# A change to a kernel

A Trainium2 kernel in raw Bass. Each change is traced through the code before it is run; then its result is given, and at the end why.

## The kernel

This version passes the check below. Parts that the changes do not touch are left out, as marked.

~~~python
from contextlib import ExitStack
import concourse.bass as bass
from concourse import mybir
ALU = mybir.AluOpType
ACT = mybir.ActivationFunctionType
F32 = mybir.dt.float32
BF16 = mybir.dt.bfloat16
I32 = mybir.dt.int32
AX_X = mybir.AxisListType.X
ds = bass.ds
P = 128
UNROLL = 4
BY_DMA = (2, 1)
BY_PE = tuple(UNROLL - n for n in BY_DMA)
SUM_BANKS = 2
RUN = 5
def build_gnn(nc, x, src, dst, edge_type, edge_weight, rel, msg_w, msg_b, upd_w, upd_b, gate_w, gate_b, out):
    N, C = x.shape
    H = C // 2
    E = src.shape[0]
    R = rel.shape[0]
    NB = -(-N // P)
    NBX = NB + 1
    LAST = N - (NB - 1) * P
    ER = max(d for d in range(1, P + 1) if E % d == 0)
    EC = E // ER
    T = -(-((E + NB * (P - 1)) // P) // (2 * UNROLL)) * 2 * UNROLL
    G = T // UNROLL
    PAIRS = G // 2
    RT = max(d for d in range(1, P + 1) if R % d == 0)
    RK = R // RT
    W0 = H + 2
    W1 = C + 2
    SPAN = RUN * P
    assert -(-(E + NB * (SPAN - 1)) // SPAN) <= G and E + SPAN <= T * P
    STEPS = -(-E // SPAN)
    FAR = float(2 * NBX * P)
    DST_ACT = NB - NB // 2
    SRC_ACT = NB // 2 + 1
    EPS = 1e-5
    B4 = 4
    CB = C // B4
    BN = max(d for d in range(1, 2 * UNROLL) if NB % d == 0)
    BATCHES = NB // BN
    BN_C = BN * C
    PIECES = [(0, UNROLL), (UNROLL, BN)]
    assert UNROLL < BN <= 7 and BATCHES % 2 and BATCHES > 3
    NCUM = NBX + 3
    FB = 5
    assert EC % FB == 0 and C == 2 * P
    rec_dram = nc.dram_tensor("edge_records", [E + P, 4], F32).ap()
    row_dram = nc.dram_tensor("rows_by_source", [T * P, W0], F32).ap()
    h_dram = nc.dram_tensor("scaled_nodes", [NB * P, W1], F32).ap()
    r_dram = nc.dram_tensor("gated_relations", [R, W1], F32).ap()
    x_halves = x.rearrange("n (h c) -> (n h) c", h=2)
    with ExitStack() as ctx:
        def sb(name, shape, dt):
            return ctx.enter_context(nc.sbuf_tensor(name, shape, dt))
        def sem(name):
            return ctx.enter_context(nc.semaphore(name))
        bank = [ctx.enter_context(nc.psum_tensor(f"bank{k}", [P, 512], F32)) for k in range(8)]
# ... lines 62 to 133 left out
        gate = sb("gate", [P, RK], F32)
        bias_col = sb("bias_col", [P, 2], F32)
        ring = sb("ring", [P, 2 * UNROLL * W1 * 2], F32)
        hg = [ring[:, q * UNROLL * W1:(q + 1) * UNROLL * W1] for q in range(2)]
        rg = [ring[:, (2 + q) * UNROLL * W1:(3 + q) * UNROLL * W1] for q in range(2)]
        xg = [ring[:, q * UNROLL * H:(q + 1) * UNROLL * H] for q in range(2)]
        xs = [ring[:, (2 * H + q * W0) * UNROLL:(2 * H + (q + 1) * W0) * UNROLL] for q in range(2)]
        RING_USED = 2 * (H + W0) * UNROLL
        out_rows = [ring[:, RING_USED + q * UNROLL * W0:RING_USED + (q + 1) * UNROLL * W0] for q in range(2)]
        run_rows = [ring[:, RING_USED + q * RUN * W0:RING_USED + (q + 1) * RUN * W0] for q in range(2)]
        RING_USED += 2 * RUN * W0
        gate_wb, bias_raw = (ring[:, RING_USED + k * C:RING_USED + (k + 1) * C] for k in range(2))
        run_base = ring[:, RING_USED + 2 * C:RING_USED + 2 * C + G]
        assert RING_USED + 2 * C + G <= 4 * UNROLL * W1
        onehot = [sb(f"onehot{q}", [P, UNROLL * P], BF16) for q in range(2)]
# ... lines 149 to 156 left out
        block_onehot = [sb(f"block_onehot{q}", [P, UNROLL * NBX], BF16) for q in range(2)]
        position = sb("position", [P, UNROLL], F32)
        ranked_sb = sb("ranked_sb", [P, UNROLL * NBX], F32)
        gather_idx = [sb(f"gather_idx{q}", [P, UNROLL], I32) for q in range(2)]
        type_idx = [sb(f"type_idx{q}", [P, UNROLL], I32) for q in range(2)]
        type_col = [sb(f"type_col{q}", [P, BY_PE[q]], F32) for q in range(2)]
        scatter_idx = [sb(f"scatter_idx{q}", [P, UNROLL], I32) for q in range(2)]
        type_onehot = [rg[q][0:RT, BY_DMA[q] * W1:BY_DMA[q] * W1 + RK * BY_PE[q] * P // 2].bitcast(BF16) for q in range(2)]
        assert RK * P // 2 <= W1
        types_bf = onehot[0]
        type_bank = bank[SUM_BANKS]
        row_bank = [[bank[SUM_BANKS + 1 + BY_PE[0] * q + t] for t in range(BY_PE[q])] for q in range(2)]
        product = [sb(f"product{q}", [P, UNROLL * W1], F32) for q in range(2)]
# ... lines 170 to 187 left out
        row_out_bank = [bank[2 + q] for q in range(2)]
# ... lines 189 to 219 left out
        ones_set = sem("ones_set")
# ... lines 221 to 254 left out
        position_ready = sem("position_ready")
        scatter_idx_ready = sem("scatter_idx_ready")
        onehot_turned_done = sem("onehot_turned_done")
        onehot_turned_copied = sem("onehot_turned_copied")
        rows_done = sem("rows_done")
        rows_ready = sem("rows_ready")
        rows_stored = [sem(f"rows_stored{q}") for q in range(2)]
        idx_ready = sem("idx_ready")
        weight0_ready = sem("weight0_ready")
        x_gathered = [sem(f"x_gathered{q}") for q in range(2)]
        x_scaled = sem("x_scaled")
        local0_ready = sem("local0_ready")
        onehot0_ready = sem("onehot0_ready")
# ... lines 268 to 321 left out
        out_stored = [sem(f"out_stored{q}") for q in range(2)]
        def blocks_of(ap, width, first, n):
            return ap.rearrange("(b p) c -> p b c", p=P)[:, ds(first, n), 0:width]
        def tiles(ap, n):
            return ap.rearrange("p (s c) -> p s c", s=n)
        def columns(engine, table, first, n, most):
            _, values = nc.values_load_multi_w_load_instructions(
                table[0:1, ds(first, n)], engines=(engine,), min_val=0, max_val=most,
                skip_runtime_bounds_check_because="the tables hold only what most allows")
            return values
        GATHERED = [16 * (UNROLL + BY_DMA[q]) for q in range(2)]
        block = ctx.enter_context(nc.Block())
        @block.sync
        def _(sp):
            def as_rows(a):
                return a.rearrange("(p c) -> p c", p=ER)
# ... lines 338 to 346 left out
            def blocks(w):
                return [[w[0], w[1], w[2], w[3]], [w[1], w[0], w[3], w[2]],
                        [w[2], w[3], w[0], w[1]], [w[3], w[2], w[1], w[0]]]
            for m, w in enumerate((msg_w, upd_w)):
                for o, line in enumerate(blocks(w)):
                    for c, piece in enumerate(line):
                        p0, c0 = (o % 2) * CB, (2 * m + o // 2) * C + c * CB
                        sp.dma_start(w_nat[p0:p0 + CB, c0:c0 + CB], piece).then_inc(weights_in, 16)
            sp.dma_start(tiles(rel_sb[0:RT, :], RK), rel.rearrange("(k p) c -> p k c", p=RT)).then_inc(weights_in, 16)
            sp.dma_start(gate_wb[:, :], gate_w.broadcast_to([P, C])).then_inc(weights_in, 16)
            sp.dma_start(gate_bb[:, :], gate_b.rearrange("(a b) -> a b", b=1).broadcast_to([P, 1])).then_inc(weights_in, 16)
# ... lines 358 to 370 left out
            sp.wait_ge(rel_ready, 1)
            sp.dma_start(r_dram.rearrange("(k p) c -> p k c", p=RT), tiles(rel_out[0:RT, :], RK)).then_inc(rel_stored, 16)
            def load_run(i, q):
                off = sp.value_load(run_offset[0:1, ds(i * 2 + q, 1)], min_val=0, max_val=E)
                sp.dma_start(run_rows[q], row_dram[ds(off, SPAN), :].rearrange("(p j) c -> p (j c)", j=RUN)
                             ).then_inc(run_in[q], 16)
            sp.wait_ge(run_tables_ready, 2)
            for q in range(2):
                sp.wait_ge(rows_stored[q], 16 * UNROLL * PAIRS)
            load_run(0, 0)
            load_run(0, 1)
            with sp.Fori(1, PAIRS) as i:
                for q in range(2):
                    sp.wait_ge(run_summed, i * 2 + (q + 1))
                    load_run(i, q)
            def store_h(g):
                for h, (first, end) in enumerate(PIECES):
                    sp.wait_ge(h_built, g * 2 + (h + 5))
                    sp.dma_start(blocks_of(h_dram, W1, g * BN + first, end - first),
                                 tiles(h_rows[h][:, 0:(end - first) * W1], end - first)).then_inc(h_stored[h], 16)
            with sp.Fori(0, BATCHES) as g:
                store_h(g)
            def store_out(g, q):
                sp.wait_ge(out_built, g + 1)
                sp.dma_start(blocks_of(out[0:(NB - 1) * P, :], C, g * BN, BN), tiles(y_out[q], BN)).then_inc(out_stored[q], 16)
            with sp.Fori(0, (BATCHES - 1) // 2) as i:
                for q in range(2):
# ... lines 398 to 400 left out
            sp.dma_start(blocks_of(out[0:(NB - 1) * P, :], C, NB - BN, BN - 1),
                         tiles(y_out[0][:, 0:(BN - 1) * C], BN - 1)).then_inc(out_stored[0], 16)
            sp.wait_ge(out_stored[0], 16 * ((BATCHES + 1) // 2 + 1))
            sp.wait_ge(out_stored[1], 16 * (BATCHES // 2))
        @block.gpsimd
        def _(pool):
# ... lines 407 to 451 left out
            pool.wait_ge(pad_stored, 16)
            pool.sem_inc(rec_ready, 1)
            pool.wait_ge(tables_ready, 3)
            pool.memset(src_sum, 0.0).then_inc(src_sum_zero, 1)
            pool.wait_ge(src_counted, 1)
            pool.memset(acc0[:, :], 0.0).then_inc(acc0_zero, 1)
            pool.wait_ge(ones_set, 4)
            def scatter_rows(n, q):
                pool.wait_ge(scatter_idx_ready, n)
                pool.wait_ge(key_ready, n)
                pool.wait_ge(rows_ready, n + 2)
                pool.sem_inc(wait_holder, 1)
                for s in range(UNROLL):
                    pool.indirect_dma_start(row_dram, bass.IndirectOffsetOnAxis(ap=scatter_idx[q][:, s:s + 1], axis=0),
                                            out_rows[q][:, s * W0:(s + 1) * W0], None).then_inc(rows_stored[q], 16)
            with pool.Fori(0, PAIRS) as i:
                for q in range(2):
                    scatter_rows(i * 2 + (q + 1), q)
            def gather_rows(n, q):
                pool.wait_ge(idx_ready, n)
                pool.wait_ge(x_scaled, n)
                pool.sem_inc(wait_holder, 1)
                for s in range(UNROLL):
                    pool.indirect_dma_start(xg[q][:, s * H:(s + 1) * H], None, x_halves,
                                            bass.IndirectOffsetOnAxis(ap=gather_idx[q][:, s:s + 1], axis=0)
                                            ).then_inc(x_gathered[q], 16)
# ... lines 478 to 484 left out
            pool.wait_ge(run_added, G + 2)
            pool.dma_start(tiles(rel_rest, RK), r_dram.rearrange("(k p) c -> p k c", p=RT)).then_inc(rel_loaded, 16)
            pool.wait_ge(rel_loaded, 16)
            for k in range(3):
# ... lines 489 to 510 left out
        def _(act):
# ... lines 512 to 522 left out
            def rec_col(i, q, f):
                return records[:, ds(i * (8 * UNROLL) + 4 * UNROLL * q, 4 * UNROLL)].rearrange(
                    "p (s f) -> p s f", f=4)[:, :, f]
            def indices0(i, q, peel=False):
                if not peel:
                    act.wait_ge(x_gathered[q], i * (16 * UNROLL))
                act.activation(gather_idx[q][:, :], rec_col(i, q, 1), ACT.Copy, scale=2.0, bias=1.0).then_inc(idx_ready, 1)
            def columns0(i, q):
                act.wait_ge(rec_in, i * (32 * UNROLL) + 32 * UNROLL)
                act.copy(src_int[q][:, :], rec_col(i, q, 1)).then_inc(src_int_ready, 1)
                act.wait_ge(rows_ready, i * 2 + (q + 1))
                act.copy(weight[q][:, :], rec_col(i, q, 2)).then_inc(weight_ready, 1)
            def copy_turned_onehot(n, q):
                act.wait_ge(onehot_turned_done, n)
                act.copy(onehot_turned[q][:, :], onehot_turned_bank[q]).then_inc(onehot_turned_copied, 1)
            def weigh_rows(i, q, peel=False):
                n = i * 2 + (q + 1)
                act.wait_ge(weight_ready, n)
                act.wait_ge(rows_done, n)
                if not peel:
                    act.wait_ge(rows_stored[q], i * (16 * UNROLL))
                for s in range(UNROLL):
                    scaled = act.mul(out_rows[q][:, s * W0:s * W0 + H], row_out_bank[q][:, s * P:s * P + H],
                                     weight[q][:, s:s + 1])
                scaled.then_inc(rows_ready, 1)
            def forward(i, q, peel=False, last=False):
                if not (last and q):
                    following = (i, 1) if q == 0 else (i + 1, 0)
                    columns0(*following)
                    copy_turned_onehot(i * 2 + (q + 2), 1 - q)
                weigh_rows(i, q, peel)
            act.sem_inc(rows_ready, 2)
            act.sem_inc(x_scaled, 2)
            columns0(0, 0)
            for q in range(2):
                indices0(0, q, peel=True)
            copy_turned_onehot(1, 0)
            for q in range(2):
                forward(0, q, peel=True)
            act.wait_ge(gate_lin, RK + 1)
            act.activation(gate[0:RT, :], gate_z[0:RT, :], ACT.Sigmoid, bias=gate_bb[0:RT, :]).then_inc(gate_ready, 1)
            with act.Fori(1, PAIRS - 1) as i:
                for q in range(2):
                    forward(i, q)
            for q in range(2):
                forward(PAIRS - 1, q, last=True)
            def backward(i, q, last=False):
                n = i * 2 + (q + 1)
                act.wait_ge(x_scaled, n)
                act.copy(weight[q][:, :], rec_col(i, q, 2)).then_inc(weight_ready, 1)
                act.wait_ge(weight_ready, n + G)
                act.wait_ge(x_gathered[q], i * (16 * UNROLL) + 16 * UNROLL)
                act.wait_ge(summed, n)
                for s in range(UNROLL):
                    scaled = act.mul(xs[q][:, s * W0:s * W0 + H], xg[q][:, s * H:(s + 1) * H], weight[q][:, s:s + 1])
                scaled.then_inc(x_scaled, 1)
                if not last:
                    indices0(i + 1, q)
# ... lines 581 to 587 left out
            for m in range(2):
                for o, c in ((0, 3), (1, 2), (2, 3)):
                    p0, c0 = (o % 2) * CB, (2 * m + o // 2) * C + c * CB
                    act.mul(w_nat[p0:p0 + CB, c0:c0 + CB], w_nat[p0:p0 + CB, c0:c0 + CB], -1.0).then_inc(negated, 1)
            for k in range(2):
                act.wait_ge(folded, 1 + k)
# ... lines 594 to 604 left out
            def node_roots(q, n):
                act.wait_ge(eps_added, n)
                act.activation(roots[q][:, :], under_root[q][:, :], ACT.Sqrt).then_inc(roots_ready, 1)
            def scaled_rows(i, g, q, first):
                act.wait_ge(x1_ready, g + 1)
                for h, (j0, end) in enumerate(PIECES):
# ... lines 611 to 618 left out
                    act.copy(tiles(h_rows[h][:, 0:(end - j0) * W1], end - j0)[:, :, C:C + 2],
                             tiles(rroots[q][:, 2 * j0:2 * end], end - j0)).then_inc(h_built, 1)
            node_roots(0, 1)
            scaled_rows(0, 0, 0, True)
# ... lines 623 to 629 left out
            scaled_rows((BATCHES - 1) // 2, BATCHES - 1, 0, False)
            def type_columns(i, q, peel):
                if not peel:
                    act.wait_ge(types_spread, i * 2 + (q - 1))
                act.copy(type_col[q][:, :], rec_col(i, q, 3)[:, BY_DMA[q]:UNROLL]).then_inc(type_col_ready, 1)
            def copy_types(q, n, peel):
                act.wait_ge(types_spread, n)
                if not peel:
                    act.wait_ge(type_onehot_ready, n - 1)
                act.activation(types_bf[:, 0:BY_PE[q] * P], type_bank[:, 0:BY_PE[q] * P], ACT.Copy, scale=1.0, bias=-float(R // 2)
                               ).then_inc(types_copied, 1)
            def indices1(i, q, peel):
                if not peel:
                    act.wait_ge(rows_gathered[q], i * GATHERED[q])
                act.copy(gather_idx[q][:, :], rec_col(i, q, 1))
                act.copy(type_idx[q][:, :], rec_col(i, q, 3)).then_inc(idx1_ready, 1)
# ... lines 646 to 656 left out
            def stage(b, p):
                act.copy(staged[p], acc1[:, ds(b * W1, C)]).then_inc(staged_ready, 1)
            def copy_turned(b, p):
                act.wait_ge(turned_done, b + 1)
                act.copy(turned[p], turned_bank[:, 0:C]).then_inc(turned_copied, 1)
            def root(q, n):
                act.wait_ge(eps1_added, n)
                act.activation(roots[q][:, 0:BN], under_root[q][:, 0:BN], ACT.Sqrt).then_inc(std_ready, 1)
            def turn_batch(i, q, last=False):
                for j in range(BN):
                    b = i * (2 * BN) + (q * BN + j)
                    p = (q * BN + j) % 2
                    copy_turned(b, p)
                    if not last or j < BN - 2:
                        stage(b + 2, p)
# ... lines 672 to 686 left out
        def _(dve):
            count = [0]
            def link(ins):
                count[0] += 1
                ins.then_inc(prep, 1)
                dve.wait_ge(prep, count[0])
# ... lines 693 to 749 left out
            TH = T // 2
# ... lines 751 to 783 left out
            for b in range(1, SRC_ACT):
                link(dve.tensor_scalar(src_count_junk, src_block_bf, float(b), 0.0, ALU.is_lt, ALU.add,
                                       accum_out=cum_src[0:ER, b:b + 1]))
            dve.wait_ge(counted_act, NB - DST_ACT + NB - SRC_ACT)
            dve.tensor_scalar(cum_src[0:ER, SRC_ACT:NB], cum_src_act[0:ER, SRC_ACT:NB], float(EC), 0.5, ALU.add,
                              ALU.mult).then_inc(src_counted, 1)
            for q in range(2):
                dve.memset(tiles(out_rows[q], UNROLL)[:, :, H:H + 1], 1.0).then_inc(ones_set, 1)
                dve.memset(tiles(xs[q], UNROLL)[:, :, H:H + 1], 1.0).then_inc(ones_set, 1)
            def field(i, q, f):
                return records[:, ds(i * (8 * UNROLL) + 4 * UNROLL * q, 4 * UNROLL)].rearrange(
                    "p (s f) -> p s f", f=4)[:, :, f]
            def bcast(ap, n=P):
                return ap.unsqueeze(2).broadcast_to([P, ap.shape[1], n])
            def every(ap, n=UNROLL):
                return ap.unsqueeze(1).broadcast_to([P, n, ap.shape[1]])
            def keys(i, q):
                n = i * 2 + (q + 1)
                dve.wait_ge(rec_in, i * (32 * UNROLL) + 32 * UNROLL)
                dve.tensor_tensor(local[q][:, :], field(i, q, 0),
                                  tile_base[:, ds(i * (2 * UNROLL) + q * UNROLL, UNROLL)],
                                  ALU.subtract).then_inc(local_ready, 1)
                dve.wait_ge(local_ready, n)
                dve.tensor_scalar(not_neg[:, :], local[q][:, :], 0.0, None, ALU.is_ge).then_inc(not_neg_ready, 1)
                dve.wait_ge(src_int_ready, n)
                dve.tensor_scalar(src_block[:, :], src_int[q][:, :], P.bit_length() - 1, None,
                                  ALU.arith_shift_right).then_inc(src_block_ready, 1)
                dve.tensor_tensor(tiles(onehot[q][:, :], UNROLL), every(iota_free[:, :]), bcast(local[q][:, :]),
                                  ALU.is_equal).then_inc(onehot_ready, 1)
                dve.wait_ge(not_neg_ready, n)
                dve.scalar_tensor_tensor(out=valid[q][:, :], in0=local[q][:, :], scalar=float(P), in1=not_neg[:, :],
                                         op0=ALU.is_lt, op1=ALU.mult).then_inc(valid_ready, 1)
                dve.wait_ge(src_block_ready, n)
                dve.wait_ge(valid_ready, n)
                dve.scalar_tensor_tensor(out=block_rel[:, :], in0=src_block[:, :], scalar=float(NB), in1=valid[q][:, :],
                                         op0=ALU.subtract, op1=ALU.mult).then_inc(block_rel_ready, 1)
            def source_blocks(q, n):
                dve.wait_ge(block_rel_ready, n)
                dve.tensor_tensor(tiles(block_onehot[q][:, :], UNROLL), every(iota_block[:, :]), bcast(block_rel[:, :], NBX),
                                  ALU.is_equal).then_inc(block_onehot_ready, 1)
            def source_keys(i, q, peel=False):
                if not peel:
                    dve.wait_ge(rows_stored[q], i * (16 * UNROLL))
                dve.scalar_tensor_tensor(out=tiles(out_rows[q], UNROLL)[:, :, H + 1], in0=field(i, q, 1), scalar=FAR,
                                         in1=valid[q][:, :], op0=ALU.subtract, op1=ALU.mult).then_inc(key_ready, 1)
            def positions(q, n):
                dve.wait_ge(ranked, n)
                dve.tensor_tensor(ranked_sb[:, :], rank_bank[:, 0:UNROLL * NBX], block_onehot[q][:, :],
                                  ALU.mult).then_inc(ranked_copied, 1)
                dve.wait_ge(ranked_copied, n)
                dve.tensor_reduce(position[:, :], tiles(ranked_sb[:, :], UNROLL), AX_X, ALU.add).then_inc(position_ready, 1)
                dve.wait_ge(position_ready, n)
                dve.tensor_copy(scatter_idx[q][:, :], position[:, :]).then_inc(scatter_idx_ready, 1)
            def forward(i, q, last=False, peel=False):
                n = i * 2 + (q + 1)
                following = None if last and q else (i, 1) if q == 0 else (i + 1, 0)
                if following:
                    keys(*following)
                positions(q, n)
                if following:
                    source_blocks(1 - q, n + 1)
                    source_keys(*following, peel=peel and q == 0)
            keys(0, 0)
            source_blocks(0, 1)
            source_keys(0, 0, peel=True)
            for q in range(2):
                forward(0, q, peel=True)
            dve.wait_ge(prep_pe, 6)
            link(dve.tensor_copy(runs[0:NBX, 0:2], bank[5][0:NBX, 0:2]))
            link(dve.tensor_tensor(runs[0:NBX, 2:3], runs[0:NBX, 1:2], runs[0:NBX, 0:1], ALU.subtract))
            link(dve.tensor_scalar(runs[0:NBX, 2:3], runs[0:NBX, 2:3], -0.5, 1.0 / SPAN, ALU.add, ALU.mult))
            dve.tensor_scalar(run_below, iota_t[0:NBX, 0:STEPS], runs[0:NBX, 2:3], 0.0, ALU.is_lt, ALU.add,
                              accum_out=runs[0:NBX, 3:4]).then_inc(run_counted, 1)
# ... lines 857 to 880 left out
            dve.wait_ge(gate_lin, RK)
            dve.tensor_reduce(gate_z[0:RT, :], tiles(rel_out[0:RT, :], RK), AX_X, ALU.add).then_inc(gate_lin, 1)
            dve.wait_ge(gate_ready, 1)
            for k in range(RK):
                link(dve.tensor_scalar(rel_out[0:RT, k * W1:k * W1 + C], rel_sb[0:RT, k * C:(k + 1) * C],
                                       gate[0:RT, k:k + 1], None, ALU.mult))
            dve.tensor_copy(tiles(rel_out[0:RT, :], RK)[:, :, C:C + 1].rearrange("p k a -> p (k a)"),
                            gate[0:RT, :]).then_inc(rel_ready, 1)
            link(dve.tensor_copy(upd_bias[:, :].rearrange("p (c b) -> p b c", b=B4),
                                 bias_raw[:, :].rearrange("p (b c) -> p b c", b=B4)))
            with dve.Fori(1, PAIRS - 1) as i:
                for q in range(2):
                    forward(i, q)
            for q in range(2):
                forward(PAIRS - 1, q, last=True)
            def onehots0(i, q):
                n = i * 2 + (q + 1)
                dve.tensor_tensor(local[q][:, :], field(i, q, 0),
                                  tile_base[:, ds(i * (2 * UNROLL) + q * UNROLL, UNROLL)],
                                  ALU.subtract).then_inc(local0_ready, 1)
                dve.wait_ge(local0_ready, n)
                dve.wait_ge(summed, n)
                dve.tensor_tensor(tiles(onehot_w[q][:, :], UNROLL), every(iota_free[:, :]), bcast(local[q][:, :]),
                                  ALU.is_equal).then_inc(onehot0_ready, 1)
            def run_onehots(i, q):
                n = i * 2 + (q + 1)
                dve.wait_ge(run_in[q], i * 16 + 16)
                dve.wait_ge(run_summed, n)
                dve.scalar_tensor_tensor(out=tiles(run_onehot[q], RUN), in0=bcast(tiles(run_rows[q], RUN)[:, :, H + 1]),
                                         scalar=run_base[:, ds(i * 2 + q, 1)], in1=every(iota_free[:, :], RUN),
                                         op0=ALU.subtract, op1=ALU.is_equal).then_inc(run_onehot_ready, 1)
            def add_sums(cols, q, n):
                dve.wait_ge(summed, n + 2)
                for s in range(UNROLL):
                    here = acc0[:, ds(cols[s], H + 1)]
                    dve.wait_ge(acc0_added, n * UNROLL + UNROLL + s)
                    dve.tensor_tensor(here, here, sum_bank[q][s], ALU.add).then_inc(acc0_added, 1)
            def add_run(cols, q, n):
                here = src_sum[:, ds(cols[UNROLL], H + 1)]
                dve.wait_ge(run_summed, n + 2)
                dve.wait_ge(run_added, n + 1)
                dve.tensor_tensor(here, here, run_bank[q], ALU.add).then_inc(run_added, 1)
            def backward(i, q, last=False):
                n = i * 2 + (q + 1)
                following = None if last and q else (i, 1) if q == 0 else (i + 1, 0)
                cols = columns(mybir.EngineType.DVE, sum_col, i * (2 * UNROLL + 2) + q * (UNROLL + 1), UNROLL + 1, NB * W0)
                if following:
                    onehots0(*following)
                add_sums(cols, q, n)
                if following:
                    run_onehots(*following)
                add_run(cols, q, n)
# ... lines 933 to 960 left out
            dve.wait_ge(x_tail_in, 16)
            def pairs_of(ap, k):
                return ap.rearrange("p (j two) -> p j two", two=2)[:, :, k]
            def mean_and_var(y, q, n, under, stats_sem, var_sem, eps_sem):
                for j in range(BN):
                    bn = dve.bn_stats(stats[:, 6 * j:6 * j + 6], y[q][:, j * C:(j + 1) * C])
                bn.then_inc(stats_sem, 1)
                dve.wait_ge(stats_sem, n)
                dve.sem_inc(wait_holder, 1)
                for j in range(BN):
                    bn = dve.bn_aggr(mean_var[q][:, 2 * j:2 * j + 2], stats[:, 6 * j:6 * j + 6])
                bn.then_inc(var_sem, 1)
                dve.wait_ge(var_sem, n)
                dve.tensor_scalar(under, pairs_of(mean_var[q], 1), EPS, None, ALU.add).then_inc(eps_sem, 1)
# ... lines 975 to 988 left out
            def normalise0(q, n):
                dve.wait_ge(roots_ready, n)
                dve.reciprocal(rroots[q][:, :], roots[q][:, :]).then_inc(rroots_ready, 1)
                dve.wait_ge(rroots_ready, n)
                for j in range(BN):
                    here = y0[q][:, j * C:(j + 1) * C]
                    y = dve.tensor_scalar(here, here, mean_var[q][:, 2 * j:2 * j + 1], rroots[q][:, 2 * j + 1:2 * j + 2],
                                          ALU.subtract, ALU.mult)
                y.then_inc(x1_ready, 1)
            def keep_updates(i, q):
                for j in range(BN):
                    b = i * (2 * BN) + (q * BN + j)
                    dve.wait_ge(x1_linear_done, b + 1)
                    dve.tensor_tensor(nodes[:, ds(b * C, C)], linear_bank[j][:, 0:C], upd_bias[:, :],
                                      ALU.add).then_inc(nodes_ready, 1)
# ... lines 1004 to 1019 left out
            def locals1(i, q):
                dve.tensor_tensor(local[q][:, :], field(i, q, 0),
                                  tile_base[:, ds(i * (2 * UNROLL) + q * UNROLL, UNROLL)],
                                  ALU.subtract).then_inc(local1_ready, 1)
            def onehots(i, q):
                n = i * 2 + (q + 1)
                dve.wait_ge(local1_ready, n)
                dve.wait_ge(summed1, n * UNROLL)
                dve.tensor_tensor(tiles(onehot_w[q][:, :], UNROLL), every(iota_free[:, :]), bcast(local[q][:, :]),
                                  ALU.is_equal).then_inc(onehot1_ready, 1)
            def type_onehots(q, n):
                dve.wait_ge(types_copied, n)
                for k in range(RK):
                    eq = dve.tensor_scalar(type_onehot[q][:, k * BY_PE[q] * P:(k + 1) * BY_PE[q] * P],
                                           types_bf[0:RT, 0:BY_PE[q] * P],
                                           iota_type[0:RT, k:k + 1], None, ALU.is_equal)
                eq.then_inc(type_onehot_ready, 1)
            def products(i, q):
                n = i * 2 + (q + 1)
                dve.wait_ge(rows_gathered[q], i * GATHERED[q] + GATHERED[q])
                dve.wait_ge(summed1, n * UNROLL)
                dma_rows = slice(0, BY_DMA[q] * W1)
                dve.tensor_tensor(product[q][:, dma_rows], hg[q][:, dma_rows], rg[q][:, dma_rows],
                                  ALU.mult).then_inc(tile_product_ready, 1)
                for t in range(BY_PE[q]):
                    here = slice((BY_DMA[q] + t) * W1, (BY_DMA[q] + t) * W1 + C + 1)
                    dve.wait_ge(rel_rows_ready, i * sum(BY_PE) + (q * BY_PE[0] + t + 1))
                    dve.tensor_tensor(product[q][:, here], hg[q][:, here], row_bank[q][t][:, 0:C + 1],
                                      ALU.mult).then_inc(tile_product_ready if t < BY_PE[q] - 1 else product_ready, 1)
            def add_sums1(i, q, cols, which):
                n = i * 2 + (q + 1)
                for s in which:
                    here = acc1[:, ds(cols[s], C + 1)]
                    dve.wait_ge(summed1, n * UNROLL + UNROLL + s + 1)
                    dve.wait_ge(acc1_added, n * UNROLL + s)
                    dve.tensor_tensor(here, here, bank[s % SUM_BANKS][:, 0:C + 1], ALU.add).then_inc(acc1_added, 1)
# ... lines 1056 to 1095 left out
            def normalise1(q, n, i=None):
                dve.wait_ge(std_ready, n)
                dve.reciprocal(rroots[q][:, 0:BN], roots[q][:, 0:BN]).then_inc(rstd_ready, 1)
                dve.wait_ge(rstd_ready, n)
                if i is not None:
                    dve.wait_ge(out_stored[q], i * 16)
                for j in range(BN):
                    y = dve.tensor_scalar(y_out[q][:, j * C:(j + 1) * C], y1[q][:, j * C:(j + 1) * C],
                                          mean_var[q][:, 2 * j:2 * j + 1], rroots[q][:, j:j + 1],
                                          ALU.subtract, ALU.mult)
                y.then_inc(out_built, 1)
# ... lines 1107 to 1120 left out
        def _(pe):
# ... lines 1122 to 1134 left out
            TH = T // 2
# ... lines 1136 to 1154 left out
            def turn_onehots(q, n):
                pe.wait_ge(onehot_ready, n)
                for s in range(UNROLL):
                    mm = pe.transpose(onehot_turned_bank[q][:, s * P:(s + 1) * P], onehot[q][:, s * P:(s + 1) * P],
                                      ident_bf[:, :])
                mm.then_inc(onehot_turned_done, 1)
            def count_blocks(q, own, others):
                here = block_onehot[q]
                mm = pe.matmul(rank_bank[:, 0:UNROLL * NBX], own[:, :], here[:, :], start=False, stop=False,
                               skip_group_check=True)
                for s in range(UNROLL):
                    first, end = others(s)
                    if first < end:
                        mm = pe.matmul(tiles(rank_bank[:, 0:UNROLL * NBX], UNROLL)[:, first:end, :], ones_bf[:, :],
                                       here[:, s * NBX:(s + 1) * NBX].unsqueeze(1).broadcast_to([P, end - first, NBX]),
                                       start=False, stop=False, skip_group_check=True)
                return mm
            def earlier_edges(q, n):
                pe.wait_ge(block_onehot_ready, n)
                count_blocks(q, later_bf, lambda s: (s + 1, UNROLL)).then_inc(ranked, 1)
            def remaining_edges(q, n):
                pe.wait_ge(ranked_copied, n)
                count_blocks(q, upto_bf, lambda s: (0, s))
            def dst_rows(cols, q, n):
                pe.wait_ge(onehot_turned_copied, n)
                pe.wait_ge(rows_ready, n)
                for s in range(UNROLL):
                    mm = pe.matmul(row_out_bank[q][:, s * P:(s + 1) * P], onehot_turned[q][:, s * P:(s + 1) * P],
                                   nodes[:, ds(cols[s], H)], start=True, stop=True)
                mm.then_inc(rows_done, 1)
            def forward(i, q, last=False, first=False):
                n = i * 2 + (q + 1)
                cols = columns(mybir.EngineType.PE, node_col, i * (2 * UNROLL) + q * UNROLL, UNROLL, NB * C)
                if not first:
                    remaining_edges(1 - q, n - 1)
                earlier_edges(q, n)
                if not (last and q):
                    turn_onehots(1 - q, n + 1)
                dst_rows(cols, q, n)
            turn_onehots(0, 1)
            forward(0, 0, first=True)
            forward(0, 1)
            pe.wait_ge(run_counted, 1)
            pe.matmul(bank[5][0:NBX, 8:9], later[0:NBX, 0:NBX], runs[0:NBX, 3:4], start=True,
                      stop=True).then_inc(prep_pe, 1)
            pe.wait_ge(run_sel, 1)
            pe.matmul(bank[6][:, 0:G], runs[0:NBX, 7:8].broadcast_to([NBX, P]), in_run, start=True, stop=True)
            pe.matmul(bank[7][:, 0:G], runs[0:NBX, 5:6].broadcast_to([NBX, P]), in_run, start=True,
                      stop=True).then_inc(prep_pe, 1)
            with pe.Fori(1, PAIRS - 1) as i:
                for q in range(2):
                    forward(i, q)
            for q in range(2):
                forward(PAIRS - 1, q, last=True)
            def dst_sums(i, q):
                n = i * 2 + (q + 1)
                pe.wait_ge(onehot0_ready, n)
                pe.wait_ge(x_scaled, n + 2)
                pe.wait_ge(acc0_added, n * UNROLL)
                for s in range(UNROLL):
                    mm = pe.matmul(sum_bank[q][s], onehot_w[q][:, s * P:(s + 1) * P], xs[q][:, s * W0:s * W0 + H + 1],
                                   start=True, stop=True)
                mm.then_inc(summed, 1)
            def run_sums(i, q):
                n = i * 2 + (q + 1)
                pe.wait_ge(run_onehot_ready, n)
                pe.wait_ge(run_added, n)
                for j in range(RUN):
                    mm = pe.matmul(run_bank[q], run_onehot[q][:, j * P:(j + 1) * P], run_rows[q][:, j * W0:j * W0 + H + 1],
                                   start=(j == 0), stop=(j == RUN - 1))
                mm.then_inc(run_summed, 1)
            pe.sem_inc(summed, 2)
            pe.sem_inc(run_summed, 2)
            pe.wait_ge(ones_set, 4)
            pe.wait_ge(rows_ready, G + 2)
            with pe.Fori(0, PAIRS) as i:
                for q in range(2):
                    dst_sums(i, q)
                    run_sums(i, q)
            pe.wait_ge(acc0_added, UNROLL * (G + 2))
# ... lines 1235 to 1254 left out
            def turn0(n, q, j):
                if j:
                    pe.wait_ge(x1_turned_copied, n - 1)
                for k in range(2):
                    mm = pe.transpose(turned_bank[:, k * P:(k + 1) * P], y0[q][:, j * C + k * P:j * C + (k + 1) * P],
                                      ident[:, :])
                mm.then_inc(x1_turned, 1)
# ... lines 1262 to 1281 left out
            pe.sem_inc(summed1, 2 * UNROLL)
            def spread_types(q, n, first=False):
                pe.wait_ge(type_col_ready, n)
                if not first:
                    pe.wait_ge(types_copied, n - 1)
                for t in range(BY_PE[q]):
                    mm = pe.matmul(type_bank[:, t * P:(t + 1) * P], type_col[q][:, t:t + 1].broadcast_to([P, P]),
                                   ident[:, :], start=True, stop=True)
                mm.then_inc(types_spread, 1)
            def relation_rows(q, n, t, parts=(0, 1, 2)):
                pe.wait_ge(type_onehot_ready, n)
                for part in parts:
                    for k in range(RK):
                        c0 = (k * BY_PE[q] + t) * P
                        mm = pe.matmul(row_bank[q][t][:, 0:C + 1], type_onehot[q][:, c0:c0 + P],
                                       rel_part[part][:, k * W1:k * W1 + C + 1], start=(part == 0 and k == 0),
                                       stop=(part == 2 and k == RK - 1))
                if 2 in parts:
                    mm.then_inc(rel_rows_ready, 1)
# ... lines 1301 to 1333 left out
            def turn(b, p, first=False):
                pe.wait_ge(staged_ready, b + 1)
                if not first:
                    pe.wait_ge(turned_copied, b)
                for k in range(2):
                    mm = pe.transpose(turned_bank[:, k * P:(k + 1) * P], staged[p][:, k * P:(k + 1) * P], ident[:, :])
                mm.then_inc(turned_done, 1)
            def batch1(i, q, last=False):
                for j in range(BN):
                    b = i * (2 * BN) + (q * BN + j)
                    p = (q * BN + j) % 2
                    if not last or j < BN - 1:
                        turn(i * (2 * BN) + (q * BN + j + 1), 1 - p)
                    pe.wait_ge(turned_copied, b + 1)
                    pe.wait_ge(agg_ready, b + 1)
                    for k in range(2):
                        mm = pe.matmul(linear_bank[j][:, 0:C], turned[p][:, k * P:(k + 1) * P],
                                       both_t[:, k * C:(k + 1) * C], start=(k == 0), stop=(k == 1))
                    mm.then_inc(linear_done, 1)
# ... lines 1353 to 1358 left out
_INS = ['x', 'src', 'dst', 'edge_type_500', 'edge_weight', 'L1_gnn_relation_emb', 'L1_gnn_msg_w', 'L1_gnn_msg_b',
        'L1_gnn_upd_w', 'L1_gnn_upd_b', 'L1_gnn_gate_w', 'L1_gnn_gate_b']
def kernel(**inputs):
# ... lines 1362 to 1367 left out
    for name in _INS:
        a = _np.ascontiguousarray(inputs[name])
        arrays[f"in_{name}_dram"] = a
        args.append(nc.dram_tensor(f"in_{name}_dram", a.shape, _mybir.dt.from_np(a.dtype), kind="ExternalInput").ap())
    shape = tuple(inputs['x'].shape)
    args.append(nc.dram_tensor("out_0_dram", shape, _mybir.dt.float32, kind="ExternalOutput").ap())
# ... lines 1374 to 1377 left out
~~~

## The check

Each version is built for the chip and then run in the instruction-level simulator with its race detector on. The run must end, and the outputs must be finite and agree with the reference within bounds. A version can fail by a data race, a semaphore race, a deadlock, NaN or inf, wrong values, a read of memory that it has not written, or a refusal by the build. The simulator fills memory that was never written with NaN and refuses most reads of bytes that still belong to an earlier tile. The race detector takes semaphore waits and drains, with what follows from them, as order. Queue order serves between TensorE's matmuls and transposes, except in the row-tile case below; on another engine it does not order a compute instruction's write after an earlier compute instruction's read, whatever the distance. It also counts as data races, when nothing orders them, two engines on one PSUM bank and 32-partition quadrant, reads included; two matmuls from different row tiles of one tiling mode into one bank and quadrant; and two Pool instructions in which different Q7 cores both read or both write the same 16 partitions, the cores being counted from each operand's start partition. A wait on an engine's compute instruction covers its earlier compute instructions. Most reads of SBUF or PSUM bytes last written under another tensor's name are refused, padding included.

## Change 1, to the kernel above

~~~diff
--- before.py
+++ after.py
@@ -14,6 +14,7 @@
 BY_PE = tuple(UNROLL - n for n in BY_DMA)
 SUM_BANKS = 2
 RUN = 5
+DEEP = 4
 def build_gnn(nc, x, src, dst, edge_type, edge_weight, rel, msg_w, msg_b, upd_w, upd_b, gate_w, gate_b, out):
     N, C = x.shape
     H = C // 2
@@ -24,9 +25,10 @@
     LAST = N - (NB - 1) * P
     ER = max(d for d in range(1, P + 1) if E % d == 0)
     EC = E // ER
-    T = -(-((E + NB * (P - 1)) // P) // (2 * UNROLL)) * 2 * UNROLL
+    T = -(-((E + NB * (P - 1)) // P) // (DEEP * UNROLL)) * DEEP * UNROLL
     G = T // UNROLL
     PAIRS = G // 2
+    ROUNDS = G // DEEP
     RT = max(d for d in range(1, P + 1) if R % d == 0)
     RK = R // RT
     W0 = H + 2
@@ -137,9 +139,10 @@
         hg = [ring[:, q * UNROLL * W1:(q + 1) * UNROLL * W1] for q in range(2)]
         rg = [ring[:, (2 + q) * UNROLL * W1:(3 + q) * UNROLL * W1] for q in range(2)]
         xg = [ring[:, q * UNROLL * H:(q + 1) * UNROLL * H] for q in range(2)]
-        xs = [ring[:, (2 * H + q * W0) * UNROLL:(2 * H + (q + 1) * W0) * UNROLL] for q in range(2)]
-        RING_USED = 2 * (H + W0) * UNROLL
-        out_rows = [ring[:, RING_USED + q * UNROLL * W0:RING_USED + (q + 1) * UNROLL * W0] for q in range(2)]
+        xs = [ring[:, (2 + q) * UNROLL * W0:(3 + q) * UNROLL * W0] for q in range(2)]
+        RING_USED = 4 * UNROLL * W0
+        out_rows = ([ring[:, RING_USED + m * UNROLL * W0:RING_USED + (m + 1) * UNROLL * W0] for m in range(2)]
+                    + [ring[:, m * UNROLL * W0:(m + 1) * UNROLL * W0] for m in range(2)])
         run_rows = [ring[:, RING_USED + q * RUN * W0:RING_USED + (q + 1) * RUN * W0] for q in range(2)]
         RING_USED += 2 * RUN * W0
         gate_wb, bias_raw = (ring[:, RING_USED + k * C:RING_USED + (k + 1) * C] for k in range(2))
@@ -160,7 +163,7 @@
         gather_idx = [sb(f"gather_idx{q}", [P, UNROLL], I32) for q in range(2)]
         type_idx = [sb(f"type_idx{q}", [P, UNROLL], I32) for q in range(2)]
         type_col = [sb(f"type_col{q}", [P, BY_PE[q]], F32) for q in range(2)]
-        scatter_idx = [sb(f"scatter_idx{q}", [P, UNROLL], I32) for q in range(2)]
+        scatter_idx = [sb(f"scatter_idx{m}", [P, UNROLL], I32) for m in range(DEEP)]
         type_onehot = [rg[q][0:RT, BY_DMA[q] * W1:BY_DMA[q] * W1 + RK * BY_PE[q] * P // 2].bitcast(BF16) for q in range(2)]
         assert RK * P // 2 <= W1
         types_bf = onehot[0]
@@ -258,7 +261,7 @@
         onehot_turned_copied = sem("onehot_turned_copied")
         rows_done = sem("rows_done")
         rows_ready = sem("rows_ready")
-        rows_stored = [sem(f"rows_stored{q}") for q in range(2)]
+        rows_stored = [sem(f"rows_stored{m}") for m in range(DEEP)]
         idx_ready = sem("idx_ready")
         weight0_ready = sem("weight0_ready")
         x_gathered = [sem(f"x_gathered{q}") for q in range(2)]
@@ -375,8 +378,8 @@
                 sp.dma_start(run_rows[q], row_dram[ds(off, SPAN), :].rearrange("(p j) c -> p (j c)", j=RUN)
                              ).then_inc(run_in[q], 16)
             sp.wait_ge(run_tables_ready, 2)
-            for q in range(2):
-                sp.wait_ge(rows_stored[q], 16 * UNROLL * PAIRS)
+            for m in range(DEEP):
+                sp.wait_ge(rows_stored[m], 16 * UNROLL * ROUNDS)
             load_run(0, 0)
             load_run(0, 1)
             with sp.Fori(1, PAIRS) as i:
@@ -455,18 +458,20 @@
             pool.memset(src_sum, 0.0).then_inc(src_sum_zero, 1)
             pool.wait_ge(src_counted, 1)
             pool.memset(acc0[:, :], 0.0).then_inc(acc0_zero, 1)
-            pool.wait_ge(ones_set, 4)
-            def scatter_rows(n, q):
+            pool.wait_ge(ones_set, 6)
+            def scatter_rows(n, m):
                 pool.wait_ge(scatter_idx_ready, n)
                 pool.wait_ge(key_ready, n)
                 pool.wait_ge(rows_ready, n + 2)
                 pool.sem_inc(wait_holder, 1)
                 for s in range(UNROLL):
-                    pool.indirect_dma_start(row_dram, bass.IndirectOffsetOnAxis(ap=scatter_idx[q][:, s:s + 1], axis=0),
-                                            out_rows[q][:, s * W0:(s + 1) * W0], None).then_inc(rows_stored[q], 16)
-            with pool.Fori(0, PAIRS) as i:
-                for q in range(2):
-                    scatter_rows(i * 2 + (q + 1), q)
+                    pool.indirect_dma_start(row_dram, bass.IndirectOffsetOnAxis(ap=scatter_idx[m][:, s:s + 1], axis=0),
+                                            out_rows[m][:, s * W0:(s + 1) * W0], None).then_inc(rows_stored[m], 16)
+            with pool.Fori(0, ROUNDS) as k:
+                for m in range(DEEP):
+                    scatter_rows(k * DEEP + (m + 1), m)
+            for m in range(2, DEEP):
+                pool.wait_ge(rows_stored[m], 16 * UNROLL * ROUNDS)
             def gather_rows(n, q):
                 pool.wait_ge(idx_ready, n)
                 pool.wait_ge(x_scaled, n)
@@ -535,37 +540,37 @@
             def copy_turned_onehot(n, q):
                 act.wait_ge(onehot_turned_done, n)
                 act.copy(onehot_turned[q][:, :], onehot_turned_bank[q]).then_inc(onehot_turned_copied, 1)
-            def weigh_rows(i, q, peel=False):
-                n = i * 2 + (q + 1)
+            def weigh_rows(k, m, peel=False):
+                n, q = k * DEEP + (m + 1), m % 2
                 act.wait_ge(weight_ready, n)
                 act.wait_ge(rows_done, n)
                 if not peel:
-                    act.wait_ge(rows_stored[q], i * (16 * UNROLL))
+                    act.wait_ge(rows_stored[m], k * (16 * UNROLL))
                 for s in range(UNROLL):
-                    scaled = act.mul(out_rows[q][:, s * W0:s * W0 + H], row_out_bank[q][:, s * P:s * P + H],
+                    scaled = act.mul(out_rows[m][:, s * W0:s * W0 + H], row_out_bank[q][:, s * P:s * P + H],
                                      weight[q][:, s:s + 1])
                 scaled.then_inc(rows_ready, 1)
-            def forward(i, q, peel=False, last=False):
-                if not (last and q):
-                    following = (i, 1) if q == 0 else (i + 1, 0)
-                    columns0(*following)
-                    copy_turned_onehot(i * 2 + (q + 2), 1 - q)
-                weigh_rows(i, q, peel)
+            def forward(k, m, peel=False, last=False):
+                q = m % 2
+                if not (last and m == DEEP - 1):
+                    columns0(k * (DEEP // 2) + (m + 1) // 2, 1 - q)
+                    copy_turned_onehot(k * DEEP + (m + 2), 1 - q)
+                weigh_rows(k, m, peel)
             act.sem_inc(rows_ready, 2)
             act.sem_inc(x_scaled, 2)
             columns0(0, 0)
             for q in range(2):
                 indices0(0, q, peel=True)
             copy_turned_onehot(1, 0)
-            for q in range(2):
-                forward(0, q, peel=True)
+            for m in range(DEEP):
+                forward(0, m, peel=True)
             act.wait_ge(gate_lin, RK + 1)
             act.activation(gate[0:RT, :], gate_z[0:RT, :], ACT.Sigmoid, bias=gate_bb[0:RT, :]).then_inc(gate_ready, 1)
-            with act.Fori(1, PAIRS - 1) as i:
-                for q in range(2):
-                    forward(i, q)
-            for q in range(2):
-                forward(PAIRS - 1, q, last=True)
+            with act.Fori(1, ROUNDS - 1) as k:
+                for m in range(DEEP):
+                    forward(k, m)
+            for m in range(DEEP):
+                forward(ROUNDS - 1, m, last=True)
             def backward(i, q, last=False):
                 n = i * 2 + (q + 1)
                 act.wait_ge(x_scaled, n)
@@ -787,8 +792,9 @@
             dve.wait_ge(counted_act, NB - DST_ACT + NB - SRC_ACT)
             dve.tensor_scalar(cum_src[0:ER, SRC_ACT:NB], cum_src_act[0:ER, SRC_ACT:NB], float(EC), 0.5, ALU.add,
                               ALU.mult).then_inc(src_counted, 1)
+            for m in range(DEEP):
+                dve.memset(tiles(out_rows[m], UNROLL)[:, :, H:H + 1], 1.0).then_inc(ones_set, 1)
             for q in range(2):
-                dve.memset(tiles(out_rows[q], UNROLL)[:, :, H:H + 1], 1.0).then_inc(ones_set, 1)
                 dve.memset(tiles(xs[q], UNROLL)[:, :, H:H + 1], 1.0).then_inc(ones_set, 1)
             def field(i, q, f):
                 return records[:, ds(i * (8 * UNROLL) + 4 * UNROLL * q, 4 * UNROLL)].rearrange(
@@ -821,33 +827,35 @@
                 dve.wait_ge(block_rel_ready, n)
                 dve.tensor_tensor(tiles(block_onehot[q][:, :], UNROLL), every(iota_block[:, :]), bcast(block_rel[:, :], NBX),
                                   ALU.is_equal).then_inc(block_onehot_ready, 1)
-            def source_keys(i, q, peel=False):
+            def source_keys(k, m, peel=False):
+                i, q = k * (DEEP // 2) + m // 2, m % 2
                 if not peel:
-                    dve.wait_ge(rows_stored[q], i * (16 * UNROLL))
-                dve.scalar_tensor_tensor(out=tiles(out_rows[q], UNROLL)[:, :, H + 1], in0=field(i, q, 1), scalar=FAR,
+                    dve.wait_ge(rows_stored[m], k * (16 * UNROLL))
+                dve.scalar_tensor_tensor(out=tiles(out_rows[m], UNROLL)[:, :, H + 1], in0=field(i, q, 1), scalar=FAR,
                                          in1=valid[q][:, :], op0=ALU.subtract, op1=ALU.mult).then_inc(key_ready, 1)
-            def positions(q, n):
+            def positions(m, n):
+                q = m % 2
                 dve.wait_ge(ranked, n)
                 dve.tensor_tensor(ranked_sb[:, :], rank_bank[:, 0:UNROLL * NBX], block_onehot[q][:, :],
                                   ALU.mult).then_inc(ranked_copied, 1)
                 dve.wait_ge(ranked_copied, n)
                 dve.tensor_reduce(position[:, :], tiles(ranked_sb[:, :], UNROLL), AX_X, ALU.add).then_inc(position_ready, 1)
                 dve.wait_ge(position_ready, n)
-                dve.tensor_copy(scatter_idx[q][:, :], position[:, :]).then_inc(scatter_idx_ready, 1)
-            def forward(i, q, last=False, peel=False):
-                n = i * 2 + (q + 1)
-                following = None if last and q else (i, 1) if q == 0 else (i + 1, 0)
+                dve.tensor_copy(scatter_idx[m][:, :], position[:, :]).then_inc(scatter_idx_ready, 1)
+            def forward(k, m, last=False, peel=False):
+                n, q = k * DEEP + (m + 1), m % 2
+                following = not (last and m == DEEP - 1)
                 if following:
-                    keys(*following)
-                positions(q, n)
+                    keys(k * (DEEP // 2) + (m + 1) // 2, 1 - q)
+                positions(m, n)
                 if following:
                     source_blocks(1 - q, n + 1)
-                    source_keys(*following, peel=peel and q == 0)
+                    source_keys(k + (m + 1) // DEEP, (m + 1) % DEEP, peel=peel and m < DEEP - 1)
             keys(0, 0)
             source_blocks(0, 1)
             source_keys(0, 0, peel=True)
-            for q in range(2):
-                forward(0, q, peel=True)
+            for m in range(DEEP):
+                forward(0, m, peel=True)
             dve.wait_ge(prep_pe, 6)
             link(dve.tensor_copy(runs[0:NBX, 0:2], bank[5][0:NBX, 0:2]))
             link(dve.tensor_tensor(runs[0:NBX, 2:3], runs[0:NBX, 1:2], runs[0:NBX, 0:1], ALU.subtract))
@@ -888,11 +896,11 @@
                             gate[0:RT, :]).then_inc(rel_ready, 1)
             link(dve.tensor_copy(upd_bias[:, :].rearrange("p (c b) -> p b c", b=B4),
                                  bias_raw[:, :].rearrange("p (b c) -> p b c", b=B4)))
-            with dve.Fori(1, PAIRS - 1) as i:
-                for q in range(2):
-                    forward(i, q)
-            for q in range(2):
-                forward(PAIRS - 1, q, last=True)
+            with dve.Fori(1, ROUNDS - 1) as k:
+                for m in range(DEEP):
+                    forward(k, m)
+            for m in range(DEEP):
+                forward(ROUNDS - 1, m, last=True)
             def onehots0(i, q):
                 n = i * 2 + (q + 1)
                 dve.tensor_tensor(local[q][:, :], field(i, q, 0),
@@ -1194,6 +1202,9 @@
             turn_onehots(0, 1)
             forward(0, 0, first=True)
             forward(0, 1)
+            for i in range(1, DEEP // 2):
+                for q in range(2):
+                    forward(i, q)
             pe.wait_ge(run_counted, 1)
             pe.matmul(bank[5][0:NBX, 8:9], later[0:NBX, 0:NBX], runs[0:NBX, 3:4], start=True,
                       stop=True).then_inc(prep_pe, 1)
@@ -1201,7 +1212,7 @@
             pe.matmul(bank[6][:, 0:G], runs[0:NBX, 7:8].broadcast_to([NBX, P]), in_run, start=True, stop=True)
             pe.matmul(bank[7][:, 0:G], runs[0:NBX, 5:6].broadcast_to([NBX, P]), in_run, start=True,
                       stop=True).then_inc(prep_pe, 1)
-            with pe.Fori(1, PAIRS - 1) as i:
+            with pe.Fori(DEEP // 2, PAIRS - 1) as i:
                 for q in range(2):
                     forward(i, q)
             for q in range(2):
@@ -1225,7 +1236,7 @@
                 mm.then_inc(run_summed, 1)
             pe.sem_inc(summed, 2)
             pe.sem_inc(run_summed, 2)
-            pe.wait_ge(ones_set, 4)
+            pe.wait_ge(ones_set, 6)
             pe.wait_ge(rows_ready, G + 2)
             with pe.Fori(0, PAIRS) as i:
                 for q in range(2):
~~~

### Trace

1. The hunks in order.
 - Constants: `DEEP = 4`; `T` rounds to 16 tiles instead of 8; `ROUNDS = G // DEEP`.
 - Ring: `xs` moves, `out_rows` gets four views, and `RING_USED` changes.
 - `scatter_idx` and `rows_stored` become four each.
 - SP waits for four `rows_stored` before `load_run`.
 - Pool: `ones_set` 6, scatter by round, and a new wait on `rows_stored[2]` and `[3]` before the gathers.
 - ACT: `weigh_rows` and `forward` by (k, m).
 - DVE: memsets, `source_keys`, `positions`, `forward` by (k, m).
 - PE: two more pre-loop forwards, loop start `DEEP // 2`, `ones_set` 6.

2. Ring layout. `C == 2 * P` gives H=128, W0=130, W1=258, and UNROLL*W0=520.
 - `xg` is 0..512 and 512..1024.
 - `out_rows[2]` is 0..520 and `out_rows[3]` is 520..1040.
 - `xs` is 1040..1560 and 1560..2080.
 - `out_rows[0]` is 2080..2600 and `out_rows[1]` is 2600..3120.
 - `run_rows` is 2080..2730 and 2730..3380.
 - `gate_wb` is 3380..3636, `bias_raw` 3636..3892, and `run_base` starts at 3892.

 The limit is 4128, so the assert needs G <= 236 (252 before). E and N are not printed, so this cannot be settled exactly; the margin fell by 16 columns and G grows by at most 2.

3. New overlap: `xg` with `out_rows[2]` and `out_rows[3]`. Can a gather overwrite rows that a scatter still reads? Pool issues every scatter first, then runs `pool.wait_ge(rows_stored[m], 16 * UNROLL * ROUNDS)` for m=2,3. Each m receives 4 scatters of 16 per round, so 64*ROUNDS is the full total. A full count means the data has landed, as the Trainium skill's DMA page states. The ACT and DVE writes of those rows come before the scatters, through `rows_ready` and `key_ready`. The gathers are safe.

4. `run_rows` lies over `out_rows[0]`, `out_rows[1]` and 260 columns beyond them. SP waits for all four semaphores at 64*ROUNDS, which covers both the DRAM write of `row_dram` and the SBUF reads.

5. `xs[1]` now reaches 2080, while `rg[0]` starts at 2064. Could a layer-1 gather into `rg[0]` meet a late PE read of `xs[1]`? Pool has `pool.wait_ge(run_added, G + 2)`. The last `run_added` follows the last `run_summed`, from a matmul issued after the last `dst_sums`; a wait on an engine's compute instruction covers its earlier compute instructions. That closes it for later Pool gathers. `out_rows[3]` stops exactly where `xs[0]` starts.

6. Ones columns. `ones_set` gets 4 from `out_rows` and 2 from `xs`, total 6, which matches both waits. Column 128 of each slot is never written by ACT (0..127) or by `source_keys` (129), so it survives all rounds. Later `xg` gathers do overwrite it in `out_rows[2]` and `[3]`, but only after their last scatter. Every byte that a scatter reads has a writer: ACT, memset, DVE.

7. ACT by numbers.
 - Round 0: m=0 calls `columns0(0,1)` and copy 2; m=1 calls `columns0(1,0)` and copy 3; m=2 calls `columns0(1,1)` and copy 4; m=3 calls `columns0(2,0)` and copy 5.
 - `weigh_rows` has n=1..4.
 - Round k=1, m=0: n=5, wait `rows_stored[0]` >= 64, which is tile 1's scatter. m=3: n=8 waits `rows_stored[3]` >= 64, tile 4.
 - Last round: m=3 skips the following work, so n ends at 4*ROUNDS = G.

 `weight[q]` keeps two slots: `columns0` for tile n waits `rows_ready` >= n, which with the initial 2 means tile n-2 was weighed.

8. DVE by numbers. `forward(0,0)` does keys(0,1), positions(0,1), source_keys(0,1). `forward(0,3)` does keys(2,0), positions(3,4), and `source_keys(1, 0, peel=False)`, waiting for `rows_stored[0]` >= 64. Inside `source_keys(1,2)`, i=3 and q=0, which is tile 7; n=7 is q=0 as well. The indices agree.

9. Is `scatter_idx[m]` overwritten while tile n-4's scatter reads it? `positions(m, n)` has no such wait itself. `source_keys(k, m)` ran in the forward before it and waited for 64*k, so all four earlier scatters of that slot are complete.

10. Did the looser depth remove an ordering for two-slot buffers?
 - `valid[q]`: tile n's write must follow `source_keys` of tile n-2. Between them DVE waits `local_ready` for tile n-1, raised by a DVE instruction after that read.
 - `src_int[q]`: ACT writes tile n after weighing n-2, which needed `rows_done` n-2, hence `block_onehot_ready` n-2, after DVE's read.
 - `block_onehot[1-q]`: `positions` waits `ranked` n, and PE issued `remaining_edges` n-1 before that.
 - `row_out_bank[q]`: PE waits `rows_ready` n.

 None of these leans on `rows_stored`.

11. Could counts on `rows_stored[m]` mix rounds? Pool scatters (k, m) only after `key_ready` n and `rows_ready` n+2. Both follow the DVE and ACT waits for 64*k, so no later increment can satisfy them early.

12. Does the longer peel hang? DVE and ACT now run four tiles before the run tables, and PE runs forwards n=1..4 before `run_counted`. PE n=4 also turns tile 5's one-hot, and DVE's keys(2,0) in `forward(0,3)` supplies it. That needs `rec_in` >= 384. The record loads are in left-out lines; SP's printed program has none after its `rel_ready` wait, and DVE already consumed a pair beyond the first before `rel_ready`. PE then loops 2..PAIRS-2 and finishes with PAIRS-1, giving G tiles. Tile 1's scatter needs `scatter_idx_ready` 1, `key_ready` 1, `rows_ready` 3, all reached early. No cycle appears.

13. Banks 5, 6 and 7 are written after four forwards instead of two. The forwards' printed output banks are 2 and 3; where `rank_bank` and `onehot_turned_bank` sit is left out, but both were already live beside banks 5..7. Larger T adds at most 8 padding tiles, sized through T in `row_dram`. Growth in SBUF is two [P,4] index tiles and small tables.

14. Left-out lines (further views of the ring, residual0, residual1, scaled_rows, batch0, edges1) could hold an early user of ring columns 0..1040; nothing printed shows one. The riskiest new access is the x gather into `xg` over `out_rows[2]` and `[3]`, closed by Pool's new wait at `16 * UNROLL * ROUNDS`. The forecast is that the version will pass, with a hidden alias or the G <= 236 assert as residual risk.

Verdict before the run: it passes the check (chance of passing: 85 in 100).

### Result

The version passed the check. It also gave the right result on a Trainium2 chip.

## Why change 1 passed

A near version deadlocked:

~~~text
DeadlockException: Deadlock detected!
simulate(): machine quiescent with 28 timeline(s) still parked — deadlock:
  core 0 I-1988: parked on SemWait { wait: SyncWait { sync_type: semaphore, id: 152, ant_name: Some("ranked"), wait_mode: sem_ge_imm, wait_value: Some(3), wait_reg: None }, receive_overhead_ns: 7 }
  core 0 I-231: parked on SemWait { wait: SyncWait { sync_type: semaphore, id: 134, ant_name: Some("rel_ready"), wait_mode: sem_ge_imm, wait_value: Some(1), wait_reg: None }, receive_overhead_ns: 0 }
[cut]
~~~

From that version to this one:

~~~diff
--- before.py
+++ after.py
@@ -1203,4 +1203,7 @@
             forward(0, 0, first=True)
             forward(0, 1)
+            for i in range(1, DEEP // 2):
+                for q in range(2):
+                    forward(i, q)
             pe.wait_ge(run_counted, 1)
             pe.matmul(bank[5][0:NBX, 8:9], later[0:NBX, 0:NBX], runs[0:NBX, 3:4], start=True,
@@ -1210,5 +1213,5 @@
             pe.matmul(bank[7][:, 0:G], runs[0:NBX, 5:6].broadcast_to([NBX, P]), in_run, start=True,
                       stop=True).then_inc(prep_pe, 1)
-            with pe.Fori(1, PAIRS - 1) as i:
+            with pe.Fori(DEEP // 2, PAIRS - 1) as i:
                 for q in range(2):
                     forward(i, q)
~~~

The version was most easily broken in the first round. DVE now runs `for m in range(DEEP): forward(0, m, peel=True)`, four tiles, before it reaches the instruction that raises `run_counted`. `positions` waits for `ranked` at n, so DVE needs counts 1 to 4 from PE. PE must therefore issue four forwards before `pe.wait_ge(run_counted, 1)`. The added loop `for i in range(1, DEEP // 2)` supplies n=3 and n=4, and `pe.Fori(DEEP // 2, PAIRS - 1)` avoids repeating them.

The near version lacks that loop. PE gives `ranked` 1 and 2 and then stops for `run_counted`, while DVE cannot raise it before `ranked` reaches 3. The message prints exactly `ranked` with wait value 3. It also prints `rel_ready` at 1, which DVE raises only after its first round, so SP is a bystander. The message is cut and PE's own wait is not visible; that half is read from the code.

The new ring overlap also holds. `xg` lies over `out_rows[2]` and `out_rows[3]`, and Pool waits for `rows_stored[m]` at `16 * UNROLL * ROUNDS` before gathering. By the Trainium skill's DMA page, only the full count shows that a DMA has finished; here it covers every scatter of the slot.

The trace in hindsight. The forecast was right. Step 12 decided it: PE runs n=1..4 before `run_counted`, matching DVE's four peeled tiles. It did not spell out the chain from `ranked` through `run_counted` that would fail otherwise. Step 3 closed the ring overlap.

One detail in step 6 is false: gathers "do overwrite it in `out_rows[2]` and `[3]`". The last ones column of `out_rows[3]` is 1038, past `xg`'s end at 1024, so seven of eight are overwritten. The conclusion stands.

Step 2's limit G <= 236, step 12's record loads, step 13's bank placement and step 14's hidden aliases rested on values or lines not printed. The result settles them for the tested shape: the assert held, the loads arrived, and no alias harmed the output, in the simulator and on the chip.

To carry over. When one engine's peeled first round grows, count the tiles every partner engine issues before its next one-time wait: here PE needed four forwards before `run_counted`, because DVE's peel waits for `ranked` up to 4.
